# A change to a kernel

A Trainium2 kernel in Tile for eight cores. Each change is traced through the code before it is run; then its result is given, and at the end why.

## The inputs

From the reference program:

~~~python
kernel_name = 'mk_seq_postln_d1_jaxref_r8_02c4b4'
_drawn_inputs = setup_float32
def setup_float32(seed: int=0):
    np.random.seed(seed)
    _w = jnp.asarray
    def _L0_attn_setup():
        import jax, jax.numpy as jnp
        import numpy as np
        DIM = 128
        HEADS = 16
        DIM_HEAD = DIM // HEADS
        LATENT = DIM // 4
        SCALE = DIM_HEAD ** (-0.5)
        key = jax.random.key(0)
        ks = jax.random.split(key, 8)
        B, S = (2, 256)
        init = lambda k, shape, fan_in: jax.random.normal(k, shape, jnp.float32) * fan_in ** (-0.5)
        return {'x': jax.random.normal(ks[0], (B, S, DIM), jnp.float32), 'Wq': init(ks[1], (DIM, DIM), DIM), 'bq': jnp.zeros((DIM,), jnp.float32), 'Wl': init(ks[2], (DIM, LATENT), DIM), 'bl': jnp.zeros((LATENT,), jnp.float32), 'Wk': init(ks[3], (LATENT, DIM), LATENT), 'bk': jnp.zeros((DIM,), jnp.float32), 'Wv': init(ks[4], (LATENT, DIM), LATENT), 'bv': jnp.zeros((DIM,), jnp.float32), 'Wo': init(ks[5], (DIM, DIM), DIM), 'bo': jnp.zeros((DIM,), jnp.float32)}
    _L0_attn_in = _L0_attn_setup()
    def _L0_ffn_setup():
        import jax, jax.numpy as jnp
        import numpy as np
        B, L, H, E, FF, C = (4, 256, 128, 8, 512, 2)
        key = jax.random.key(0)
        ks = jax.random.split(key, 6)
        s = 0.02
        return {'x': jax.random.normal(ks[0], (B, L, H), dtype=jnp.float32), 'Wg': jax.random.normal(ks[1], (H, E), dtype=jnp.float32) * s, 'W1': jax.random.normal(ks[2], (E, H, FF), dtype=jnp.float32) * s, 'b1': jnp.zeros((E, FF), dtype=jnp.float32), 'W2': jax.random.normal(ks[3], (E, FF, H), dtype=jnp.float32) * s, 'b2': jnp.zeros((E, H), dtype=jnp.float32)}
    _L0_ffn_in = _L0_ffn_setup()
    _d = {'L0_attn_x': _L0_attn_in['x'], 'L0_attn_Wq': _L0_attn_in['Wq'], 'L0_attn_bq': _L0_attn_in['bq'], 'L0_attn_Wl': _L0_attn_in['Wl'], 'L0_attn_bl': _L0_attn_in['bl'], 'L0_attn_Wk': _L0_attn_in['Wk'], 'L0_attn_bk': _L0_attn_in['bk'], 'L0_attn_Wv': _L0_attn_in['Wv'], 'L0_attn_bv': _L0_attn_in['bv'], 'L0_attn_Wo': _L0_attn_in['Wo'], 'L0_attn_bo': _L0_attn_in['bo'], 'L0_ffn_Wg': _L0_ffn_in['Wg'], 'L0_ffn_W1': _L0_ffn_in['W1'], 'L0_ffn_b1': _L0_ffn_in['b1'], 'L0_ffn_W2': _L0_ffn_in['W2'], 'L0_ffn_b2': _L0_ffn_in['b2']}
    _x0 = _d['L0_attn_x']
    _d['L0_attn_x'] = jax.random.normal(jax.random.fold_in(jax.random.key(0), 1), (16, 256, 128), dtype=_x0.dtype)
    del _x0
    return _d
def setup_float32(seed=0):
    import zlib
    import numpy as np
    out = dict(_drawn_inputs(seed))
    spreads = {'L0_attn_bq': (0.0, 0.436),
     'L0_attn_bl': (0.0, 0.1),
     'L0_attn_bk': (0.0, 0.8),
     'L0_attn_bv': (0.0, 0.1),
     'L0_attn_bo': (0.0, 0.1),
     'L0_ffn_b1': (0.0, 0.427),
     'L0_ffn_b2': (0.0, 0.1)}
    factors = {}
    for name, (base, spread) in spreads.items():
        noise = np.random.default_rng([zlib.crc32(name.encode()), seed]).standard_normal(out[name].shape)
        drawn = base * np.exp(spread * noise) if base else spread * noise
        out[name] = jnp.asarray(drawn.astype(out[name].dtype))
    for name, factor in factors.items():
        out[name] = (out[name] * factor).astype(out[name].dtype)
    return out
def setup_inputs():
    return {k: jnp.asarray(v).astype(jnp.bfloat16) for k, v in setup_float32(0).items()}
~~~

## The kernel

This version passes the check below.

~~~python
import numpy as np
import ml_dtypes
import concourse.bass as bass
from concourse import mybir
from concourse.libnrt import CoreAddress, get_dma_mask_from_physical, logical_to_physical_core_id
BF16 = mybir.dt.bfloat16
FP16 = mybir.dt.float16
F32 = mybir.dt.float32
ALU = mybir.AluOpType
ACTF = mybir.ActivationFunctionType
AX = mybir.AxisListType
ET = mybir.EngineType
DIM = 128
NH = 16
DH = 8
LAT = 32
E = 8
FF = 512
K_SEL = 1024
EPS = 1e-5
SCALE = DH ** -0.5
NCAND = 16
SAFE = 72.0
NITER = 6
GROUPS = [list(range(8))]
def input_shard_spec():
    return {"L0_attn_x": (("core_a", "core_b", "hbm"), None, None)}
def _consts():
    p = np.arange(128)
    ident = np.eye(128, dtype=np.float32)
    heads = (p[:, None] // DH == p[None, :] // DH).astype(np.float32)
    cbf = heads.astype(ml_dtypes.bfloat16)
    cols = []
    c = p % NCAND
    offs = [2.0 * (c + 1) / 17.0 ** (i + 1) for i in range(NITER)] + [np.zeros(128)]
    cols.append(offs[0] - 1.0)
    for i in range(NITER):
        cols.append(offs[i + 1] - offs[i])
    for i in range(NITER):
        cols += [np.full(128, 2.0 / 17.0 ** (i + 1))] * NCAND
    cf = np.stack(cols, axis=1).astype(np.float32)
    cf = np.concatenate([cf, ident], axis=1).astype(np.float32)
    c16 = (p[:, None] % NCAND == np.arange(NCAND)[None, :]).astype(np.float16)
    return cbf, np.ascontiguousarray(cf), c16
def kernel(tc, ins, outs):
    nc = tc.nc
    out = outs[0]
    x_d = ins["L0_attn_x"]
    cbf_np, cf_np, c16_np = _consts()
    cbf_d = nc.inline_tensor(cbf_np, name="k_cbf")
    cf_d = nc.inline_tensor(cf_np, name="k_cf")
    c16_d = nc.inline_tensor(c16_np, name="k_c16")
    NCF = cf_np.shape[1]
    with tc.sbuf_pool(name="w", bufs=1) as wp, tc.sbuf_pool(name="work", bufs=4) as kp, \
            tc.psum_pool(name="small", bufs=1) as smp, tc.manual_schedule(engines={ET.PE, ET.Activation, ET.DVE, ET.Pool, ET.SP}):
        a2a_in = wp.tile([128, 512], F32, name="a2a_in")
        a2a_out = wp.tile([128, 512], F32, name="a2a_out")
        tau_all = wp.tile([128, 8, 1], F32, name="tau_all")
        o_mine = [wp.tile([128, 2, 128], BF16, name=f"o_mine{b}") for b in range(2)]
        o_all = [wp.tile([128, 8, 256], BF16, name=f"o_all{b}") for b in range(2)]
        with tc.collective(replica_groups=GROUPS, shared_outs=[a2a_out[:], tau_all[:], o_all[0][:], o_all[1][:]],
                           sems=5) as cc:
            s_tau, s_a2a, s_out = cc.sems[0], cc.sems[1:3], cc.sems[3:5]
            x_sb = wp.tile([128, 4, 128], BF16, name="x_sb")
            identt = wp.tile([128, 128], BF16, name="identt")
            ident = identt[:]
            heads = wp.tile([128, 128], BF16, name="heads")
            hm = wp.tile([128, NH], F32, name="hm")
            vmask = wp.tile([128, 4], F32, name="vmask")
            wl = wp.tile([128, 128], BF16, name="wl")
            wq = wp.tile([128, 128], BF16, name="wq")
            wk = wp.tile([128, 128], BF16, name="wk")
            wv = wp.tile([128, 128], BF16, name="wv")
            bl = wp.tile([128, 1], BF16, name="bl")
            bq = wp.tile([128, 1], BF16, name="bq")
            bo = wp.tile([128, 128], BF16, name="bo")
            wo = wp.tile([128, 128], BF16, name="wo")
            cf = wp.tile([128, NCF], F32, name="cf")
            m16 = wp.tile([128, NCAND], FP16, name="m16")
            wg = wp.tile([128, E], BF16, name="wg")
            wg0 = wp.tile([128, E], BF16, name="wg0")
            w1 = wp.tile([128, E, FF], BF16, name="w1")
            w10 = wp.tile([128, E, FF], BF16, name="w10")
            w2 = wp.tile([128, E, 4, 128], BF16, name="w2")
            b2z = wp.tile([128, 4, 128], BF16, name="b2z")
            dum = wp.tile([1, 8], F32, name="dum")
            onesb = wp.tile([128, 128], BF16, name="onesb")
            km = wp.tile([128, 2, 4, 256], BF16, name="km")
            nc.gpsimd.memset(identt[:], 0.0)
            nc.gpsimd.affine_select(out=identt[:], in_=identt[:], pattern=[[-1, 128]], compare_op=ALU.not_equal,
                                    fill=1.0, base=0, channel_multiplier=1)
            nc.vector.memset(onesb[:], 1.0)
            nc.vector.memset(dum[:], 0.0)
            nc.vector.memset(wl[:, LAT:128], 0.0)
            nc.vector.memset(bl[:], 0.0)
            nc.vector.memset(bl[LAT:LAT + 1, :], 1.0)
            nc.vector.memset(wk[:], 0.0)
            nc.vector.memset(wv[:], 0.0)
            nc.vector.memset(hm[:], 1.0)
            nc.vector.memset(km[:, 0], 0.0)
            def xload(eng, b):
                eng.dma_start(out=x_sb[:, 2 * b:2 * b + 2, :], in_=x_d[b].rearrange("(p i) d -> p i d", i=2))
            xload(nc.sync, 0)
            nc.scalar.dma_start(out=wl[:, 0:LAT], in_=ins["L0_attn_Wl"][:, :])
            nc.sync.dma_start(out=wq[:], in_=ins["L0_attn_Wq"][:, :])
            nc.scalar.dma_start(out=bl[0:LAT, :], in_=ins["L0_attn_bl"][:].unsqueeze(1))
            nc.sync.dma_start(out=wk[0:LAT, :], in_=ins["L0_attn_Wk"][:, :])
            nc.sync.dma_start(out=bq[:], in_=ins["L0_attn_bq"][:].unsqueeze(1))
            nc.gpsimd.dma_start(out=wk[LAT:LAT + 1, :], in_=ins["L0_attn_bk"][:].unsqueeze(0))
            xload(nc.sync, 1)
            nc.gpsimd.affine_select(out=hm[:], in_=hm[:], pattern=[[-DH, NH]], compare_op=ALU.is_ge,
                                    fill=0.0, base=0, channel_multiplier=1)
            nc.gpsimd.affine_select(out=hm[:], in_=hm[:], pattern=[[DH, NH]], compare_op=ALU.is_ge,
                                    fill=0.0, base=DH - 1, channel_multiplier=-1)
            nc.gpsimd.dma_start(out=wv[0:LAT, :], in_=ins["L0_attn_Wv"][:, :])
            nc.gpsimd.dma_start(out=wv[LAT:LAT + 1, :], in_=ins["L0_attn_bv"][:].unsqueeze(0))
            C0 = 0
            C1 = C0 + 1 + NITER
            C2 = C1 + NITER * NCAND
            identf = cf[:, C2:C2 + 128]
            nc.scalar.activation(dum[:], dum[:], ACTF.Exp)
            gbh = wp.tile([128, 128], BF16, name="gbh")
            gb = wp.tile([128, 4, E], F32, name="gb")
            mhalf = wp.tile([128, 4], F32, name="mhalf")
            half = wp.tile([128, 1], F32, name="half")
            latT = wp.tile([128, 512], BF16, name="latT")
            vaug = wp.tile([128, 4, NH, DH + 1], BF16, name="vaug")
            ht = wp.tile([128, 4, 128], BF16, name="ht")
            nc.vector.memset(vaug[:, :, :, DH:DH + 1], 1.0)
            nc.vector.memset(ht[:, :, 0:1], 1.0)
            nc.vector.memset(bo[:], 0.0)
            nc.vector.memset(gbh[:], 0.0)
            nc.gpsimd.memset(mhalf[:], -0.5)
            nc.gpsimd.memset(half[:], 0.5)
            nc.gpsimd.memset(km[:, 1], 0.0)
            nc.gpsimd.memset(b2z[:], 0.0)
            nc.gpsimd.memset(w10[0:1, :, :], 0.0)
            nc.sync.dma_start(out=wo[:], in_=ins["L0_attn_Wo"][:, :])
            nc.sync.dma_start(out=bo[0:1, :], in_=ins["L0_attn_bo"][:].unsqueeze(0))
            nc.sync.dma_start(out=cf[:], in_=cf_d[:, :])
            nc.sync.dma_start(out=heads[:], in_=cbf_d[:, :])
            nc.sync.dma_start(out=m16[:], in_=c16_d[:, :])
            nc.sync.dma_start(out=wg[:], in_=ins["L0_ffn_Wg"][:, :])
            nc.sync.dma_start(out=wg0[:], in_=ins["L0_ffn_Wg"][0:1, :].broadcast_to([128, E]))
            W1 = ins["L0_ffn_W1"]
            nc.sync.dma_start(out=w1[0:1, :, :], in_=ins["L0_ffn_b1"][:, :].unsqueeze(0))
            for g in range(2):
                es = slice(4 * g, 4 * g + 4)
                nc.sync.dma_start(out=w1[1:128, es, :], in_=W1[es, 1:128, :].rearrange("e h f -> h e f"))
                nc.sync.dma_start(out=w10[1:128, es, :],
                                  in_=W1[es, 0:1, :].rearrange("e h f -> h e f").broadcast_to([127, 4, FF]))
            for g in range(2):
                es = slice(4 * g, 4 * g + 4)
                nc.sync.dma_start(out=w2[:, es], in_=ins["L0_ffn_W2"][es].rearrange("e (c p) h -> p e c h", p=128))
            for t in range(4):
                nc.sync.dma_start(out=b2z[8 * t:8 * t + 8, t, :], in_=ins["L0_ffn_b2"][:, :])
            xT = wp.tile([128, 512], BF16, name="xT")
            qT = wp.tile([128, 512], BF16, name="qT")
            qm = wp.tile([128, 2, 4, 256], BF16, name="qm")
            hT = wp.tile([128, 4, 128], BF16, name="hT")
            def tok(b):
                return slice(b * 256, (b + 1) * 256)
            pools = {}
            def ps_pool(tag):
                return pools.get(tag, smp)
            def warm(n, tag):
                w_ps = ps_pool(tag).tile([128, 128], F32, name="w_ps", tag=tag)
                for _ in range(n):
                    nc.tensor.matmul(w_ps[:], lhsT=onesb[:], rhs=onesb[:], start=True, stop=True)
            def proj_x(b, tag):
                t_ps = smp.tile([128, 256], BF16, name="t_ps", tag=tag)
                for i in range(2):
                    nc.tensor.transpose(t_ps[:, i * 128:(i + 1) * 128], x_sb[:, 2 * b + i, :], ident)
                nc.vector.tensor_copy(xT[:, tok(b)], t_ps[:])
            def proj_lat(b, tag):
                lat_ps = smp.tile([128, 256], F32, name="lat_ps", tag=tag)
                nc.tensor.matmul(lat_ps[:], lhsT=wl[:], rhs=xT[:, tok(b)], start=True, stop=True)
                nc.vector.tensor_scalar(latT[:, tok(b)], lat_ps[:], bl[:], None, op0=ALU.add)
            def mul_q(b, dst):
                nc.tensor.matmul(dst, lhsT=wq[:], rhs=xT[:, tok(b)], start=True, stop=True)
            def proj_q(b, dst, eng):
                if eng is nc.scalar:
                    nc.scalar.activation(qT[:, tok(b)], dst, ACTF.Identity, bias=bq[:])
                else:
                    nc.vector.tensor_scalar(qT[:, tok(b)], dst, bq[:], None, op0=ALU.add)
            def proj_k(b, dst):
                nc.tensor.matmul(dst, lhsT=wk[:], rhs=latT[:, tok(b)], start=True, stop=True)
            def rows_k(b, src, r, eng):
                rows = slice(32 * r, 32 * r + 32)
                if eng is nc.scalar:
                    nc.scalar.copy(km[rows, b, r, :], src[rows, :])
                else:
                    nc.vector.tensor_copy(km[rows, b, r, :], src[rows, :])
            def mask_q(b, v):
                nc.vector.tensor_scalar(qm[:, b, v, :], qT[:, tok(b)], vmask[:, v:v + 1], None, op0=ALU.mult)
            def proj_v(b, tag):
                v_ps = smp.tile([128, 2, 128], F32, name="v_ps", tag=tag)
                for i in range(2):
                    t = 2 * b + i
                    nc.tensor.matmul(v_ps[:, i, :], lhsT=latT[:, t * 128:(t + 1) * 128], rhs=wv[:],
                                     start=True, stop=True)
                nc.vector.tensor_copy(vaug[:, 2 * b:2 * b + 2, :, 0:DH],
                                      v_ps[:].rearrange("p t (h d) -> p t h d", h=NH))
            UNITS = [(b, jb, rp, vp) for b in range(2) for rp in range(2) for vp in range(2) for jb in range(2)]
            s_tiles, p_tiles, pvs = {}, {}, {}
            def scores(g):
                b, jb, rp, vp = UNITS[g]
                s_ps = bigp.tile([128, 2, 2, 256], F32, name="s_ps", tag="bg")
                s_tiles[g] = s_ps
                for ri in range(2):
                    nc.tensor.matmul(s_ps[:, ri], lhsT=km[:, b, 2 * rp + ri, jb * 128:(jb + 1) * 128],
                                     rhs=qm[:, b, 2 * vp:2 * vp + 2, :], start=True, stop=True)
            def expo(g):
                pt = kp.tile([128, 2, 2, 256], BF16, name="pt")
                p_tiles[g] = pt
                nc.scalar.activation(pt[:], s_tiles.pop(g)[:], ACTF.Exp, scale=SCALE)
            def pvmul(g):
                b, jb, rp, vp = UNITS[g]
                blk = 2 * b + jb
                first = g % 8 == 0
                if first:
                    pvs[b] = smp.tile([128, 2, NH, DH + 1], F32, name="pv", tag="B" if b == 0 else "A")
                pv, pt = pvs[b], p_tiles.pop(g)
                for ri in range(2):
                    for vi in range(2):
                        h = 4 * (2 * rp + ri) + 2 * vp + vi
                        for ib in range(2):
                            nc.tensor.matmul(pv[:, ib, h, :], lhsT=pt[:, ri, vi, ib * 128:(ib + 1) * 128],
                                             rhs=vaug[:, blk, h, :], start=first, stop=(jb == 1),
                                             skip_group_check=True)
                            first = False
            ats, ys, mvs, rss, bnd_ps = {}, {}, {}, {}, {}
            at_all = wp.tile([128, 2, 2, 128], BF16, name="at_all")
            def att_norm(b, rp, n=1):
                pv, H2 = pvs[b], n * NH // 2
                hs = slice(rp * NH // 2, rp * NH // 2 + H2)
                rec = kp.tile([128, 2, H2], F32, name="rec")
                nc.vector.reciprocal(rec[:], pv[:, :, hs, DH])
                nc.vector.tensor_tensor(at_all[:, b].rearrange("p i (h d) -> p i h d", h=NH)[:, :, hs, :],
                                        pv[:, :, hs, 0:DH],
                                        rec[:].unsqueeze(3).broadcast_to([128, 2, H2, DH]), op=ALU.mult)
            def att_res(b, tag):
                yx = ps_pool(tag).tile([128, 272], F32, name="y_ps", tag=tag)
                bnd_ps[b] = yx
                y_ps = yx[:, 0:256].rearrange("p (i d) -> p i d", i=2)
                ys[b] = y_ps
                for i in range(2):
                    nc.tensor.matmul(y_ps[:, i, :], lhsT=ident, rhs=x_sb[:, 2 * b + i, :], start=(i == 0), stop=False,
                                     skip_group_check=True)
                    nc.tensor.matmul(y_ps[:, i, :], lhsT=onesb[:], rhs=bo[:], start=False, stop=False,
                                     skip_group_check=True)
            def att_T(b, tag):
                aT_ps = ps_pool(tag).tile([128, 2, 128], BF16, name="aT_ps", tag=tag)
                for i in range(2):
                    nc.tensor.transpose(aT_ps[:, i, :], at_all[:, b, i, :], ident)
                aT = kp.tile([128, 2, 128], BF16, name="aT")
                nc.vector.tensor_copy(aT[:], aT_ps[:])
                ats[b] = aT
            def att_out(b):
                aT = ats.pop(b)
                for i in range(2):
                    nc.tensor.matmul(ys[b][:, i, :], lhsT=aT[:, i, :], rhs=wo[:], start=False, stop=True,
                                     skip_group_check=True)
            def ln_stats(src, key):
                st = kp.tile([128, 2, 6], F32, name="st")
                mv = kp.tile([128, 2, 2], F32, name="mv")
                for i in range(2):
                    nc.vector.bn_stats(st[:, i, :], src[:, i, :])
                for i in range(2):
                    nc.vector.bn_aggr(mv[:, i, :], st[:, i, :])
                ve = kp.tile([128, 2], F32, name="ve")
                nc.vector.tensor_scalar(ve[:], mv[:, :, 1], EPS, None, op0=ALU.add)
                rs = kp.tile([128, 2], F32, name="rs")
                nc.gpsimd.tensor_tensor(rs[:], ve[:], mhalf[:, 0:2], op=ALU.pow)
                mvs[key], rss[key] = mv, rs
            def att_ht(b):
                for i in range(2):
                    nc.vector.tensor_scalar(ht[:, 2 * b + i, 1:128], ys[b][:, i, 1:128], mvs[b][:, i, 0:1],
                                            rss[b][:, i:i + 1], op0=ALU.subtract, op1=ALU.mult)
            h0 = wp.tile([128, 4], BF16, name="h0")
            def att_h0(b):
                for i in range(2):
                    nc.vector.tensor_scalar(h0[:, 2 * b + i:2 * b + i + 1], ys[b][:, i, 0:1], mvs[b][:, i, 0:1],
                                            rss[b][:, i:i + 1], op0=ALU.subtract, op1=ALU.mult)
            def put_h0(b):
                nc.gpsimd.tensor_copy(ht[:, 2 * b:2 * b + 2, 0], h0[:, 2 * b:2 * b + 2])
            def ht_T(b, tag):
                hT_ps = ps_pool(tag).tile([128, 2, 128], BF16, name="hT_ps", tag=tag)
                for i in range(2):
                    nc.tensor.transpose(hT_ps[:, i, :], ht[:, 2 * b + i, :], ident)
                nc.vector.tensor_copy(hT[:, 2 * b:2 * b + 2, :], hT_ps[:])
            hTf = hT[:].rearrange("p t k -> p (t k)")
            def logits(b, tag):
                l_ps = ps_pool(tag).tile([128, 256], F32, name="l_ps", tag=tag)
                nc.tensor.matmul(l_ps[:], lhsT=wgr[:].rearrange("p e c -> p (e c)"), rhs=hTf[:, tok(b)],
                                 start=True, stop=True)
                nc.vector.tensor_copy(a2a_in[:, tok(b)], l_ps[:])
            lt = wp.tile([128, 4, E], F32, name="lt")
            lts = {}
            def logits_T(t):
                if t == 0:
                    lts[0] = smp.tile([128, 4, E], F32, name="lt_ps", tag="B")
                nc.tensor.matmul(lts[0][:, t, :], lhsT=a2a_in[:, t * 128:(t + 1) * 128],
                                 rhs=identf.rearrange("p (e c) -> p e c", c=NCAND)[:, :, 0],
                                 start=True, stop=True)
                if t == 3:
                    nc.vector.tensor_copy(lt[:], lts[0][:])
            wgp = wp.tile([128, E], BF16, name="wgp")
            wgr = wp.tile([128, E, NCAND], BF16, name="wgr")
            w1p = wp.tile([128, E, FF], BF16, name="w1p")
            sq = wp.tile([128, E], BF16, name="sq")
            bnd2 = wp.tile([128, 1], F32, name="bnd2")
            bnd = wp.tile([128, 1], F32, name="bnd")
            off = wp.tile([128, 1 + NITER], F32, name="off")
            stp = wp.tile([128, NITER, NCAND + 1], F32, name="stp")
            def prep_gate():
                nc.vector.tensor_sub(wgp[:], wg[:], wg0[:])
                nc.vector.tensor_copy(wgr[:], wgp[:].unsqueeze(2).broadcast_to([128, E, NCAND]))
                nc.vector.tensor_mul(sq[:], wg[:], wg[:])
            def prep_norm():
                nrm = bnd_ps[0][:, 264:264 + E]
                nc.tensor.matmul(nrm, lhsT=onesb[:], rhs=sq[:], start=False, stop=True, skip_group_check=True)
                nc.vector.tensor_reduce(bnd2[:], nrm, axis=AX.X, op=ALU.max)
                nc.vector.tensor_scalar(bnd2[:], bnd2[:], 128.0 * 1.05, 1e-12, op0=ALU.mult, op1=ALU.add)
                nc.gpsimd.tensor_tensor(bnd[:], bnd2[:], half[:], op=ALU.pow)
            def prep_steps():
                nc.vector.tensor_scalar(off[:], cf[:, C0:C1], bnd[:], None, op0=ALU.mult)
                nc.vector.tensor_scalar(stp[:, :, 0:NCAND], cf[:, C1:C2].rearrange("p (i c) -> p i c", c=NCAND),
                                        bnd[:], None, op0=ALU.mult)
            def prep_w1(e):
                nc.gpsimd.tensor_sub(w1p[:, e, :], w1[:, e, :], w10[:, e, :])
            FU = [(b, e) for b in range(2) for e in range(E)]
            u_tiles, h_tiles, y2s = {}, {}, {}
            ysb = wp.tile([128, E, 4, 128], BF16, name="ysb")
            def ffn1(f, half_):
                b, e = FU[f]
                if half_ == 0:
                    u_tiles[f] = fp.tile([128, 4, 256], F32, name="u_ps", tag="u")
                for c in (2 * half_, 2 * half_ + 1):
                    nc.tensor.matmul(u_tiles[f][:, c, :], lhsT=w1p[:, e, c * 128:(c + 1) * 128], rhs=hTf[:, tok(b)],
                                     start=True, stop=True)
            def gelu(f):
                hid = kp.tile([128, 4, 256], BF16, name="hid")
                h_tiles[f] = hid
                nc.scalar.activation(hid[:], u_tiles.pop(f)[:], ACTF.Gelu)
            def ffn2(f, i):
                b, e = FU[f]
                if i == 0:
                    y2s[f] = fp.tile([128, 2, 128], F32, name="y2", tag="y2")
                hid = h_tiles[f]
                for c in range(4):
                    nc.tensor.matmul(y2s[f][:, i, :], lhsT=hid[:, c, i * 128:(i + 1) * 128], rhs=w2[:, e, c, :],
                                     start=(c == 0), stop=(c == 3))
            def ffn_ev(f):
                b, e = FU[f]
                y2 = y2s.pop(f)
                if f in GATED - GATED_ACT:
                    for i in range(2):
                        nc.vector.tensor_scalar(ysb[:, e, 2 * b + i, :], y2[:, i, :], gb[:, 2 * b + i, e:e + 1],
                                                None, op0=ALU.mult)
                elif f in GATED:
                    for i in range(2):
                        nc.scalar.activation(ysb[:, e, 2 * b + i, :], y2[:, i, :], ACTF.Copy,
                                             scale=gb[:, 2 * b + i, e:e + 1])
                elif f % 4 == 3:
                    nc.scalar.copy(ysb[:, e, 2 * b:2 * b + 2, :], y2[:])
                else:
                    nc.vector.tensor_copy(ysb[:, e, 2 * b:2 * b + 2, :], y2[:])
            cmp = wp.tile([128, 512], FP16, name="cmp")
            srch = {"cand": off[:, 0:1]}
            def send_logits(b):
                inc = cc.remote_dma_broadcast_einops(a2a_out[:, tok(b)], a2a_in[:, tok(b)], remote_sem=s_a2a[b],
                                                     rearrange="R (S c) f -> S (R c) f")
                cc.wait_inc(s_a2a[b], inc, acquire=[a2a_out[:, tok(b)]])
            def search_init():
                n_ps = smp.tile([128, NCAND + 1], F32, name="n_ps", tag="A")
                nc.vector.memset(n_ps[:, NCAND:NCAND + 1], 1e9)
                srch["n"] = n_ps
            def search_first(b):
                if b == 0:
                    srch["cnt2"] = kp.tile([128, 2], FP16, name="cnt2")
                with nc.allow_low_precision(reason="counts up to 512 are exact in fp16"):
                    nc.vector.tensor_scalar(cmp[:, tok(b)], a2a_out[:, tok(b)], srch["cand"], 0.0, op0=ALU.is_ge,
                                            op1=ALU.add, accum_out=srch["cnt2"][:, b:b + 1])
                if b == 0:
                    nc.vector.tensor_add(stp[:, 0, NCAND:NCAND + 1], srch["cand"], off[:, 1:2])
            def search_count(it):
                cnt = kp.tile([128, 1], FP16, name="cnt")
                with nc.allow_low_precision(reason="counts up to 512 are exact in fp16"):
                    nc.vector.tensor_scalar(cmp[:], a2a_out[:], srch["cand"], 0.0, op0=ALU.is_ge, op1=ALU.add,
                                            accum_out=cnt[:])
                srch["cnt"] = cnt
                nc.vector.tensor_add(stp[:, it, NCAND:NCAND + 1], srch["cand"], off[:, it + 1:it + 2])
            def search_sum(it):
                parts = [srch["cnt2"][:, 0:1], srch["cnt2"][:, 1:2]] if it == 0 else [srch["cnt"][:]]
                for k, c in enumerate(parts):
                    nc.tensor.matmul(srch["n"][:, 0:NCAND], lhsT=c.broadcast_to([128, 128]), rhs=m16[:],
                                     start=(k == 0), stop=(k == len(parts) - 1))
            def search_update(it):
                ge = kp.tile([128, NCAND + 1], F32, name="ge")
                cand = kp.tile([128, 1], F32, name="cand")
                nc.vector.scalar_tensor_tensor(ge[:], srch["n"][:], float(K_SEL) - 0.5, stp[:, it, :],
                                               op0=ALU.is_ge, op1=ALU.mult, accum_out=cand[:])
                srch["cand"] = cand[:]
            def search_send():
                inc = cc.remote_dma_broadcast_einops(tau_all[:], srch["cand"], remote_sem=s_tau,
                                                     repeat="R p f -> S p R f")
                cc.wait_inc(s_tau, inc, acquire=[tau_all[:]])
            sg = wp.tile([128, 4, E], F32, name="sg")
            gT = wp.tile([128, 128], BF16, name="gT")
            zs = {}
            def gate_sig():
                nc.scalar.activation(sg[:], lt[:], ACTF.Tanh, scale=0.5)
                nc.vector.tensor_scalar(sg[:], sg[:], 0.5, 0.5, op0=ALU.mult, op1=ALU.add)
            def gates():
                gm = wp.tile([128, 4, E], F32, name="gm")
                nc.vector.tensor_tensor(gm[:], lt[:], tau_all[:].rearrange("p r f -> p (r f)").unsqueeze(1).broadcast_to([128, 4, E]), op=ALU.is_ge)
                nc.vector.tensor_tensor(gb[:], gm[:], sg[:], op=ALU.mult)
                nc.gpsimd.tensor_copy(gbh[:, 0:32].rearrange("p (t e) -> p t e", e=E), gb[:])
            def gates_T():
                gT_ps = smp.tile([128, 128], BF16, name="gT_ps", tag="A")
                nc.tensor.transpose(gT_ps[:], gbh[:], ident)
                nc.vector.tensor_copy(gT[:], gT_ps[:])
            dgs = {}
            def diag(t, e, eng):
                dg = dgp.tile([128, 128], BF16, name="dg", tag=f"dg{t}_{e}")
                dgs[t, e] = dg
                if eng == "v":
                    nc.vector.tensor_scalar(dg[:], ident, gb[:, t, e:e + 1], None, op0=ALU.mult)
                elif eng == "p":
                    nc.gpsimd.tensor_scalar(dg[:], ident, gb[:, t, e:e + 1], 1.0, op0=ALU.mult, op1=ALU.mult)
                else:
                    nc.scalar.activation(dg[:], ident, ACTF.Copy, scale=gb[:, t, e:e + 1])
            def comb_start(b, tag):
                z_ps = smp.tile([128, 2, 128], F32, name="z_ps", tag=tag)
                zs[b] = z_ps
                for i in range(2):
                    t = 2 * b + i
                    nc.tensor.matmul(z_ps[:, i, :], lhsT=ident, rhs=ht[:, t, :], start=(i == 0), stop=False,
                                     skip_group_check=True)
                    nc.tensor.matmul(z_ps[:, i, :], lhsT=gT[:], rhs=b2z[:, t, :], start=False, stop=False,
                                     skip_group_check=True)
            def comb(b, i, e, last):
                t = 2 * b + i
                lhsT = ident if 8 * b + e in GATED else dgs[t, e][:]
                nc.tensor.matmul(zs[b][:, i, :], lhsT=lhsT, rhs=ysb[:, e, t, :], start=False, stop=last,
                                 skip_group_check=True)
            nbs = {}
            def final_bias(b):
                nm = kp.tile([128, 2], F32, name="nm")
                nc.vector.tensor_scalar(nm[:], mvs[2 + b][:, :, 0], -1.0, None, op0=ALU.mult)
                nb = kp.tile([128, 2], F32, name="nb")
                nc.gpsimd.tensor_tensor(nb[:], nm[:], rss[2 + b][:], op=ALU.mult)
                nbs[b] = nb
            def final(b, i, on_act):
                z, mv, rs = zs[b], mvs[2 + b], rss[2 + b]
                if on_act:
                    nc.scalar.activation(o_mine[b][:, i, :], z[:, i, :], ACTF.Identity, scale=rs[:, i:i + 1],
                                         bias=nbs[b][:, i:i + 1])
                else:
                    nc.vector.tensor_scalar(o_mine[b][:, i, :], z[:, i, :], mv[:, i, 0:1], rs[:, i:i + 1],
                                            op0=ALU.subtract, op1=ALU.mult)
            def phys(arm, r):
                return logical_to_physical_core_id(arm.logical - arm.logical % 8 + r, arm.node_id_4)
            def deliver(b):
                ov = out[:, :, :].rearrange("(r b) (p i) d -> b p r (i d)", r=8, b=2, i=2)[b]
                mine = o_mine[b][:].rearrange("p t h -> p (t h)")
                engines = [ET.Pool, ET.SP] if b == 0 else [ET.Pool, ET.SP, ET.Activation]
                for arm in tc.SwitchCoreId(engines, n=512):
                    me = arm.logical % 8
                    if me == 0:
                        inc = sum(get_dma_mask_from_physical(phys(arm, r), phys(arm, 0)).bit_count()
                                  for r in range(1, 8))
                        if b == 0:
                            nc.sync.dma_start(out=ov[:, 0], in_=mine)
                            cc.wait_inc(s_out[b], inc, acquire=[o_all[b][:]])
                            nc.sync.dma_start(out=ov[:, 1:8], in_=o_all[b][:, 1:8])
                        else:
                            nc.scalar.dma_start(out=ov[:, 0], in_=mine)
                            cc.wait_inc(s_out[b], inc, acquire=[o_all[b][:]])
                            nc.sync.dma_start(out=ov[:, 1:5], in_=o_all[b][:, 1:5])
                            nc.scalar.dma_start(out=ov[:, 5:8], in_=o_all[b][:, 5:8])
                    else:
                        to = CoreAddress.from_physical(phys(arm, 0))
                        cc.remote_dma(o_all[b][:, me, :], mine, remote_sem=s_out[b], pid=to.pnc, routing_id=to.rid,
                                      dma_engine_mask=get_dma_mask_from_physical(phys(arm, me), phys(arm, 0)))
            mk = wp.tile([128, 2], F32, name="mk")
            flag = wp.tile([1, 1], mybir.dt.int32, name="flag")
            def k_max(b, src):
                nc.vector.tensor_reduce(mk[:, b:b + 1], src, axis=AX.X, op=ALU.max, apply_absolute_value=True)
            prod = wp.tile([128, 1], BF16, name="prod")
            overs = wp.tile([128, 1], BF16, name="overs")
            def bound_prod():
                mq = wp.tile([128, 1], F32, name="mq")
                nc.vector.tensor_reduce(mq[:], qT[:], axis=AX.X, op=ALU.max, apply_absolute_value=True)
                nc.vector.scalar_tensor_tensor(prod[:], mk[:, 0:1], mk[:, 1:2], mq[:], op0=ALU.max, op1=ALU.mult)
            def bound_heads():
                hs = bnd_ps[0][:, 256:257]
                nc.tensor.matmul(hs, lhsT=heads[:], rhs=prod[:], start=False, stop=True, skip_group_check=True)
                nc.vector.tensor_scalar(overs[:], hs, SAFE / SCALE, None, op0=ALU.is_gt)
            def bound_flag():
                n_over = bnd_ps[0][0:1, 258:259]
                nc.tensor.matmul(n_over, lhsT=overs[:], rhs=onesb[:, 0:1], start=False, stop=True,
                                 skip_group_check=True)
                nc.vector.tensor_copy(flag[:], n_over)
            def attention_max():
                with tc.For_i(0, 2, 1) as b, tc.For_i(0, 2, 1) as i, tc.For_i(0, 4, 1) as r:
                    s_ps = bigp.tile([128, 4, 256], F32, name="sx_ps", tag="bg")
                    for v in range(4):
                        nc.tensor.matmul(s_ps[:, v, :],
                                         lhsT=qm[:].rearrange("p b v t -> p (b v t)")[
                                             :, bass.ds(b * 1024 + i * 128 + v * 256, 128)],
                                         rhs=km[:].rearrange("p b r t -> p (b r t)")[
                                             :, bass.ds(b * 1024 + r * 256, 256)], start=True, stop=True)
                    nm = xp.tile([128, 4], F32, name="nm")
                    nc.vector.tensor_reduce(nm[:], s_ps[:], axis=AX.X, op=ALU.max)
                    nc.vector.tensor_scalar(nm[:], nm[:], -SCALE, None, op0=ALU.mult)
                    px = xp.tile([128, 4, 256], BF16, name="px")
                    for v in range(4):
                        nc.scalar.activation(px[:, v, :], s_ps[:, v, :], ACTF.Exp, scale=SCALE, bias=nm[:, v:v + 1])
                    t_ps = bigp.tile([128, 8, 128], BF16, name="tx_ps", tag="bg")
                    for k in range(8):
                        nc.tensor.transpose(t_ps[:, k, :], px[:, k // 2, (k % 2) * 128:(k % 2 + 1) * 128], ident)
                    pT = xp.tile([128, 8, 128], BF16, name="pT")
                    nc.vector.tensor_copy(pT[:], t_ps[:])
                    o_ps = bigp.tile([128, 4, DH + 1], F32, name="ox_ps", tag="bg")
                    D1 = DH + 1
                    for k in range(8):
                        nc.tensor.matmul(o_ps[:, k // 2, :], lhsT=pT[:, k, :],
                                         rhs=vaug[:].rearrange("p t h d -> p (t h d)")[
                                             :, bass.ds(b * (2 * NH * D1) + r * (4 * D1)
                                                        + ((k % 2) * NH + k // 2) * D1, D1)],
                                         start=(k % 2 == 0), stop=(k % 2 == 1))
                    nc.vector.tensor_copy(
                        pvs[1][:].rearrange("p i h d -> p (i h d)")[
                            :, bass.ds(i * (NH * D1) + r * (4 * D1), 4 * D1)].rearrange("p (h d) -> p h d", d=D1),
                        o_ps[:])
                    rx = xp.tile([128, 4], F32, name="rx")
                    nc.vector.reciprocal(rx[:], o_ps[:, :, DH])
                    nc.vector.tensor_tensor(
                        at_all[:].rearrange("p b i f -> p (b i f)")[
                            :, bass.ds(b * 256 + i * 128 + r * 32, 32)].rearrange("p (h d) -> p h d", d=DH),
                        o_ps[:, :, 0:DH], rx[:].unsqueeze(2).broadcast_to([128, 4, DH]), op=ALU.mult)
            with tc.psum_pool(name="big", bufs=3) as bigp:
                pools["bg"] = bigp
                warm(16, "B")
                proj_x(0, "A")
                q0 = bigp.tile([128, 256], F32, name="q0", tag="bg")
                k0 = bigp.tile([128, 256], F32, name="k0", tag="bg")
                warm(4, "B")
                proj_lat(0, "A")
                nc.vector.tensor_reduce(vmask[:], hm[:].rearrange("p (r v) -> p v r", v=4), axis=AX.X, op=ALU.add)
                mul_q(0, q0[:])
                proj_q(0, q0[:], nc.scalar)
                warm(4, "B")
                proj_k(0, k0[:])
                rows_k(0, k0, 0, nc.scalar)
                rows_k(0, k0, 1, nc.scalar)
                mask_q(0, 0)
                mask_q(0, 1)
                warm(7, "B")
                scores(0)
                scores(1)
                rows_k(0, k0, 2, nc.vector)
                rows_k(0, k0, 3, nc.vector)
                mask_q(0, 2)
                mask_q(0, 3)
                k_max(0, k0[:])
                proj_v(0, "A")
                proj_x(1, "B")
                qk1 = {}
                def side(g):
                    if g == 0:
                        proj_lat(1, "A")
                    elif g == 1:
                        t = smp.tile([128, 2, 256], F32, name="qk1", tag="A")
                        qk1["k"] = t[:, 1, :]
                        mul_q(1, t[:, 0, :])
                        proj_k(1, t[:, 1, :])
                        proj_q(1, t[:, 0, :], nc.vector)
                        for v in range(2):
                            mask_q(1, v)
                        for r in range(2):
                            rows_k(1, t[:, 1, :], r, nc.vector)
                    elif g == 2:
                        for r in range(2, 4):
                            rows_k(1, qk1["k"], r, nc.vector)
                        k_max(1, qk1["k"])
                        for v in range(2, 4):
                            mask_q(1, v)
                    elif g == 5:
                        proj_v(1, "A")
                        bound_prod()
                        prep_w1(0)
                        prep_w1(1)
                        prep_w1(2)
                    elif g == 6:
                        prep_gate()
                    elif g == 7:
                        att_norm(0, 0, 2)
                    elif g == 8:
                        att_T(0, "B")
                    elif g == 9:
                        att_res(0, "B")
                        att_out(0)
                        bound_heads()
                        ln_stats(ys[0], 0)
                    elif g == 10:
                        prep_norm()
                        bound_flag()
                        prep_w1(3)
                    elif g == 11:
                        att_norm(1, 0)
                        att_ht(0)
                        att_h0(0)
                        prep_steps()
                        prep_w1(4)
                    elif g == 13:
                        warm(4, "bg")
                        ht_T(0, "bg")
                    elif g == 14:
                        warm(8, "bg")
                    elif g == 15:
                        att_res(1, "B")
                for g in range(16):
                    expo(g)
                    if g + 2 < 16:
                        scores(g + 2)
                    pvmul(g)
                    side(g)
                    if g == 13:
                        over = nc.values_load(flag[:], engines=[ET.PE, ET.Activation, ET.DVE, ET.Pool, ET.SP])
                with tc.sbuf_pool(name="xp", bufs=2) as xp:
                    with tc.If(over != 0, preferred_fallthrough_block=False):
                        attention_max()
                        att_T(0, "bg")
                        att_res(0, "bg")
                        att_out(0)
                        ln_stats(ys[0], 0)
                        att_ht(0)
                        att_h0(0)
                        ht_T(0, "bg")
            with tc.psum_pool(name="ffn", bufs=2, reuse_waits="tile") as fp, tc.sbuf_pool(name="dgp", bufs=1) as dgp:
                nc.scalar.activation(dum[:], dum[:], ACTF.Gelu)
                GATED = {13, 14, 15}
                GATED_ACT = {13, 14, 15}
                ev = []
                def at(t, fn, *a):
                    ev.append((t, len(ev), fn, a))
                T0, TF = 3.3, 1.07
                at(-1, att_norm, 1, 1)
                at(0.8, att_T, 1, "A")
                at(0.9, ffn1, 0, 0)
                at(1.1, ffn1, 0, 1)
                at(1.5, att_out, 1)
                at(1.6, ffn1, 1, 0)
                at(1.8, ffn1, 1, 1)
                at(1.6, ln_stats, ys, 1)
                at(2.1, logits, 0, "A")
                at(3.0, send_logits, 0)
                at(3.3, att_ht, 1)
                at(4.7, ht_T, 1, "A")
                at(5.2, logits, 1, "A")
                at(5.5, send_logits, 1)
                at(5.55, search_first, 0)
                at(3.31, att_h0, 1)
                at(5.45, put_h0, 0)
                at(5.45, put_h0, 1)
                at(5.51, search_init)
                at(2.1, prep_w1, 5)
                at(2.2, prep_w1, 6)
                at(2.3, prep_w1, 7)
                for t in range(4):
                    at(8.6 + 1.5 * t, logits_T, t)
                at(14.2, gate_sig)
                TS, TI = 7.75, 1.5
                at(TS, search_first, 1)
                for it in range(NITER):
                    if it:
                        at(TS + TI * it, search_count, it)
                    at(TS + TI * it + .74, search_sum, it)
                    at(TS + TI * it + 1.15, search_update, it)
                TE = TS + TI * NITER
                at(TE, search_send)
                TG = TE + 1.2
                at(TG, gates)
                for f in range(16):
                    base = T0 + TF * f
                    at(base - 1.0, gelu, f)
                    if f + 2 < 16:
                        at(base, ffn1, f + 2, 0)
                        at(base + .26, ffn1, f + 2, 1)
                    at(base + .53, ffn2, f, 0)
                    at(base + .79, ffn2, f, 1)
                    at(base + (1.4 if f % 4 == 3 or f in GATED_ACT else 1.1), ffn_ev, f)
                def diags(b, e0, e1, engs):
                    k = 0
                    for e in range(e0, e1):
                        if 8 * b + e in GATED:
                            continue
                        for i in range(2):
                            diag(2 * b + i, e, engs[k % len(engs)])
                            k += 1
                def combine(b, e, last=False):
                    for i in range(2):
                        comb(b, i, e, last)
                at(TG + .3, diags, 0, 0, 1, "v")
                at(TG + .31, diags, 0, 1, 8, "vpv")
                at(TG + .4, gates_T)
                TC = T0 + TF * 15 + .7
                at(TC, comb_start, 0, "A")
                for k, e in enumerate(range(8)):
                    at(TC + .1 * k, combine, 0, e, k == 7)
                TZ = TC + 1
                at(TC, diags, 1, 0, 3, "vp")
                at(TC + .6, diags, 1, 3, 5, "aapa")
                at(TZ, ln_stats, zs, 0)
                at(TZ, final_bias, 0)
                at(TZ, comb_start, 1, "B")
                for k, e in enumerate([0, 1, 5, 6, 2, 3, 4, 7]):
                    at(TZ + .1 + .05 * k, combine, 1, e, k == 7)
                at(TZ + .9, final, 0, 0, True)
                at(TZ + 1.05, final, 0, 1, True)
                at(TZ + 1.1, deliver, 0)
                at(TZ + 1.2, ln_stats, zs, 1)
                at(TZ + 1.3, final_bias, 1)
                at(TZ + 2.3, final, 1, 0, False)
                at(TZ + 2.3, final, 1, 1, True)
                ev.sort(key=lambda q: (q[0], q[1]))
                for _, _, fn, a in ev:
                    if fn is ln_stats:
                        a = (a[0][a[1]], a[1] + (2 if a[0] is zs else 0))
                    fn(*a)
                deliver(1)
~~~

## The check

Each version is built for the chip and then run in the instruction-level simulator with its race detector on. The run must end, and the outputs must be finite and agree with the reference within bounds. A version can fail by a data race, a semaphore race, a deadlock, NaN or inf, wrong values, a read of memory that it has not written, or a refusal by the build. The simulator fills memory that was never written with NaN and refuses most reads of bytes that still belong to an earlier tile. Tile gives a tile its slot at its first write; tiles of one tag take their slots in the order in which the code first writes them, while other ready work may be reordered; a deadlock over slots is found when the kernel is built.

## Change 1, to the kernel above

~~~diff
--- before.py
+++ after.py
@@ -32,7 +32,7 @@
     cbf = heads.astype(ml_dtypes.bfloat16)
     cols = []
     c = p % NCAND
-    offs = [2.0 * (c + 1) / 17.0 ** (i + 1) for i in range(NITER)] + [np.zeros(128)]
+    offs = [2.0 * (c + 1) / 17.0 ** (i + 1) for i in range(NITER)] + [np.full(128, -(2.0 ** -20))]
     cols.append(offs[0] - 1.0)
     for i in range(NITER):
         cols.append(offs[i + 1] - offs[i])
@@ -268,9 +268,9 @@
                     nc.vector.bn_stats(st[:, i, :], src[:, i, :])
                 for i in range(2):
                     nc.vector.bn_aggr(mv[:, i, :], st[:, i, :])
+                rs = kp.tile([128, 2], F32, name="rs")
                 ve = kp.tile([128, 2], F32, name="ve")
                 nc.vector.tensor_scalar(ve[:], mv[:, :, 1], EPS, None, op0=ALU.add)
-                rs = kp.tile([128, 2], F32, name="rs")
                 nc.gpsimd.tensor_tensor(rs[:], ve[:], mhalf[:, 0:2], op=ALU.pow)
                 mvs[key], rss[key] = mv, rs
             def att_ht(b):
@@ -297,13 +297,12 @@
                 nc.vector.tensor_copy(a2a_in[:, tok(b)], l_ps[:])
             lt = wp.tile([128, 4, E], F32, name="lt")
             lts = {}
-            def logits_T(t):
-                if t == 0:
+            def logits_T(b):
+                if b == 0:
                     lts[0] = smp.tile([128, 4, E], F32, name="lt_ps", tag="B")
-                nc.tensor.matmul(lts[0][:, t, :], lhsT=a2a_in[:, t * 128:(t + 1) * 128],
-                                 rhs=identf.rearrange("p (e c) -> p e c", c=NCAND)[:, :, 0],
-                                 start=True, stop=True)
-                if t == 3:
+                for t in (2 * b, 2 * b + 1):
+                    nc.tensor.matmul(lts[0][:, t, :], lhsT=hT[:, t, :], rhs=wgp[:], start=True, stop=True)
+                if b == 1:
                     nc.vector.tensor_copy(lt[:], lts[0][:])
             wgp = wp.tile([128, E], BF16, name="wgp")
             wgr = wp.tile([128, E, NCAND], BF16, name="wgr")
@@ -354,15 +353,11 @@
             def ffn_ev(f):
                 b, e = FU[f]
                 y2 = y2s.pop(f)
-                if f in GATED - GATED_ACT:
-                    for i in range(2):
-                        nc.vector.tensor_scalar(ysb[:, e, 2 * b + i, :], y2[:, i, :], gb[:, 2 * b + i, e:e + 1],
-                                                None, op0=ALU.mult)
-                elif f in GATED:
+                if f in GATED:
                     for i in range(2):
                         nc.scalar.activation(ysb[:, e, 2 * b + i, :], y2[:, i, :], ACTF.Copy,
                                              scale=gb[:, 2 * b + i, e:e + 1])
-                elif f % 4 == 3:
+                elif f in EV_ACT:
                     nc.scalar.copy(ysb[:, e, 2 * b:2 * b + 2, :], y2[:])
                 else:
                     nc.vector.tensor_copy(ysb[:, e, 2 * b:2 * b + 2, :], y2[:])
@@ -435,10 +430,11 @@
                 z_ps = smp.tile([128, 2, 128], F32, name="z_ps", tag=tag)
                 zs[b] = z_ps
                 for i in range(2):
-                    t = 2 * b + i
-                    nc.tensor.matmul(z_ps[:, i, :], lhsT=ident, rhs=ht[:, t, :], start=(i == 0), stop=False,
+                    nc.tensor.matmul(z_ps[:, i, :], lhsT=ident, rhs=ht[:, 2 * b + i, :], start=(i == 0), stop=False,
                                      skip_group_check=True)
-                    nc.tensor.matmul(z_ps[:, i, :], lhsT=gT[:], rhs=b2z[:, t, :], start=False, stop=False,
+            def comb_bias(b):
+                for i in range(2):
+                    nc.tensor.matmul(zs[b][:, i, :], lhsT=gT[:], rhs=b2z[:, 2 * b + i, :], start=False, stop=False,
                                      skip_group_check=True)
             def comb(b, i, e, last):
                 t = 2 * b + i
@@ -616,10 +612,10 @@
                         prep_steps()
                         prep_w1(4)
                     elif g == 13:
-                        warm(4, "bg")
+                        warm(6, "bg")
                         ht_T(0, "bg")
                     elif g == 14:
-                        warm(8, "bg")
+                        warm(4, "bg")
                     elif g == 15:
                         att_res(1, "B")
                 for g in range(16):
@@ -643,11 +639,11 @@
             with tc.psum_pool(name="ffn", bufs=2, reuse_waits="tile") as fp, tc.sbuf_pool(name="dgp", bufs=1) as dgp:
                 nc.scalar.activation(dum[:], dum[:], ACTF.Gelu)
                 GATED = {13, 14, 15}
-                GATED_ACT = {13, 14, 15}
+                EV_ACT = {3, 7, 11, 12, 13, 14, 15}
                 ev = []
                 def at(t, fn, *a):
                     ev.append((t, len(ev), fn, a))
-                T0, TF = 3.3, 1.07
+                T0, TF = 3.3, 1.08
                 at(-1, att_norm, 1, 1)
                 at(0.8, att_T, 1, "A")
                 at(0.9, ffn1, 0, 0)
@@ -662,7 +658,7 @@
                 at(4.7, ht_T, 1, "A")
                 at(5.2, logits, 1, "A")
                 at(5.5, send_logits, 1)
-                at(5.55, search_first, 0)
+                at(5.45, search_first, 0)
                 at(3.31, att_h0, 1)
                 at(5.45, put_h0, 0)
                 at(5.45, put_h0, 1)
@@ -670,8 +666,8 @@
                 at(2.1, prep_w1, 5)
                 at(2.2, prep_w1, 6)
                 at(2.3, prep_w1, 7)
-                for t in range(4):
-                    at(8.6 + 1.5 * t, logits_T, t)
+                at(9.5, logits_T, 0)
+                at(11.0, logits_T, 1)
                 at(14.2, gate_sig)
                 TS, TI = 7.75, 1.5
                 at(TS, search_first, 1)
@@ -692,7 +688,7 @@
                         at(base + .26, ffn1, f + 2, 1)
                     at(base + .53, ffn2, f, 0)
                     at(base + .79, ffn2, f, 1)
-                    at(base + (1.4 if f % 4 == 3 or f in GATED_ACT else 1.1), ffn_ev, f)
+                    at(base + (1.4 if f in EV_ACT else 1.6 if f == 0 else 1.1), ffn_ev, f)
                 def diags(b, e0, e1, engs):
                     k = 0
                     for e in range(e0, e1):
@@ -704,20 +700,23 @@
                 def combine(b, e, last=False):
                     for i in range(2):
                         comb(b, i, e, last)
-                at(TG + .3, diags, 0, 0, 1, "v")
-                at(TG + .31, diags, 0, 1, 8, "vpv")
-                at(TG + .4, gates_T)
-                TC = T0 + TF * 15 + .7
-                at(TC, comb_start, 0, "A")
+                at(TG + .3, diags, 0, 0, 3, "vpv")
+                at(TG + .35, gates_T)
+                at(TG + .4, diags, 0, 3, 8, "vpv")
+                TC = T0 + TF * 15 + .5
+                at(TG, comb_start, 1, "B")
+                at(TC - .05, comb_start, 0, "A")
                 for k, e in enumerate(range(8)):
                     at(TC + .1 * k, combine, 0, e, k == 7)
+                at(TC + .25, comb_bias, 0)
                 TZ = TC + 1
-                at(TC, diags, 1, 0, 3, "vp")
-                at(TC + .6, diags, 1, 3, 5, "aapa")
+                at(TC, diags, 1, 0, 3, "vpvpvv")
+                at(TC + .5, diags, 1, 3, 4, "ap")
                 at(TZ, ln_stats, zs, 0)
                 at(TZ, final_bias, 0)
-                at(TZ, comb_start, 1, "B")
-                for k, e in enumerate([0, 1, 5, 6, 2, 3, 4, 7]):
+                at(TZ, comb_bias, 1)
+                at(TZ + .05, diags, 1, 4, 5, "a")
+                for k, e in enumerate([0, 1, 5, 6, 2, 3, 7, 4]):
                     at(TZ + .1 + .05 * k, combine, 1, e, k == 7)
                 at(TZ + .9, final, 0, 0, True)
                 at(TZ + 1.05, final, 0, 1, True)
~~~

### Trace

1. The hunks in order.
- `_consts`: the last `offs` entry goes from zeros to -2^-20; reaches column 6 of the first block of `cf`, then `off[:, 6]`, `cand`, `tau_all`.
- `ln_stats`: the `rs` tile call moves above `ve`; pool `kp`, 4 slots.
- `logits_T`: takes b, multiplies `hT[:, t, :]` by `wgp`; PSUM tag "B".
- `ffn_ev`: the DVE gated branch goes; `EV_ACT` selects the ACT copy.
- `comb_start` loses its bias matmuls; new `comb_bias`.
- `warm` counts become 6 and 4, tag "bg".
- `GATED_ACT` becomes `EV_ACT`, which adds f=12; TF 1.08.
- `search_first(0)` moves to 5.45; `logits_T` to 9.5 and 11.0; `ffn_ev(0)` to base+1.6.
- Tail: `diags` regrouped, TC moved, `comb_start(1,"B")` at TG, combine order of b=1 ends in 7, 4.

2. The offset constant. Does -2^-20 leak into earlier trips? `cols` holds `offs[0]-1` and the differences `offs[i+1]-offs[i]`. Only i=5 sees the new entry: -2^-20 - 2(c+1)/17^6. `prep_steps` scales it by `bnd`. `search_count(5)` puts `cand + off[:, 6]` into `stp[:, 5, 16]`, and `search_update(5)` always keeps that column because n there is 1e9. So the final candidate is the old one minus `bnd`·2^-20, equal for all 16 candidates. Trips 0 and 3 use columns 1 and 4, unchanged.

3. How large is that slack? A gate column has norm about 0.02·sqrt(128)=0.226, so `bnd` is about 0.226·sqrt(134.4)=2.6 and the slack about 2.5e-6. The last search step is 2/17^6·2.6, about 2.2e-7. Could an unwanted token pass `is_ge`? With 4096 tokens of spread 0.226 the density near the upper quartile is about 5700 per unit, so 0.014 extra tokens per expert, near 0.11 over eight. Even one would alter a single token by one borderline expert. A small residual risk to values.

4. Does the slack cover the new logits? Old `lt` was a selected copy of `a2a_in`, the same bits the search counted. New `lt_ps[tok, e]` sums `hT[k, tok]·wgp[k, e]`, the same bf16 products as in `logits`, where `wgr` is a copy of `wgp`. Only the fp32 summation order can differ, an error of about 1e-7 for logits below 1. The slack of 2.5e-6 is larger, so tokens selected by the search stay selected.

5. Shapes of the new matmul: lhsT [128, 128] bf16, rhs [128, 8] bf16, both in SBUF, output [128, 8] fp32 in PSUM. Row 0 of `hT` is 1, from `ht[:, :, 0:1]`; row 0 of `wgp` is `wg[0]-wg0`, which is 0, as in `logits`. Both halves of `hT` exist: `ht_T(0,"bg")` at g=13 (again inside the If), `ht_T(1,"A")` at 4.7. Does `put_h0` spoil it? It writes `ht` at 5.45, not `hT`. No later write of `hT` is printed.

6. The bank of `lt_ps`. Each of four matmuls has `start=True` on its own 8 columns. The Trainium skill's PSUM page says first_mm clears bits, not data, over the bank; each group is one matmul, so the earlier columns survive. t=0,1 at 9.5, t=2,3 at 11.0, then `if b == 1` copies all four to `lt`. `gate_sig` at 14.2 and `gates` at 17.95 read it afterwards.

7. Tag "B" has one slot. First writes: `y_ps` of `att_res(1,"B")`, `lt_ps` at 9.5, `z_ps` of b=1 at TG. TG = 7.75+9+1.2 = 17.95. Last reads of `ys[1]` are `att_ht` 3.3 and `att_h0` 3.31; the last read of `lt_ps` is the DVE copy at 11.0. Every release precedes the next first write in issue order, so no slot cycle arises here.

8. Tag "A": `n_ps` ends with `search_update(5)` at 16.4; `gT_ps` at 18.3; TC = 3.3+16.2+.5 = 20.0, so `z_ps` of b=0 is first written at 19.95. The `gT` copy sits beside its transpose. No early claim.

9. Does splitting `comb_start` break accumulation? For b=1, i=0 carries `start=True` at 17.95 and i=1 has start False onto cleared bits, which overwrites. `comb_bias(1)` at 21.0 adds with set bits before the combines from 21.1. For b=0: start 19.95, combines from 20.0, bias 20.25, final combine 20.7. Both biases precede their `last`, and `gT` was written at 18.3. `ht` column 0 was replaced at 5.45. Nothing else claims the bank in between, since the slot is held until `final`. Each sum has the same terms.

10. Is every diagonal made before use? b=0: e 0..2 at 18.25, 3..7 at 18.35, used from 20.0. b=1: e 0..2 at 20.0, e 3 at 20.5, e 4 at 21.05; 5, 6, 7 skipped as 13, 14, 15 in `GATED`. Combine e=4 comes at 21.45, so `dgs[t, 4]` exists. It has k=7 and carries `last`. Tags `dg{t}_{e}` are each made once. Engine letters only pick forms the passing version already issues, with `ident` and `gb` in SBUF.

11. Evacuations. f=0: base 3.3, at 4.9; `y2` has 2 slots and `ffn2(2,0)` comes at 5.99, after it. f=12: base 16.26, ACT copy at 17.66, before `ffn2(14,0)` at 18.95. f=13: base 17.34, ACT at 18.74, after `gates` at 17.95 has written `gb`; `ffn2(15,0)` is at 20.03. f=15 at 20.9, and combine e=7 is at 21.4. Could PE stall for ever behind f=13? Its `gb` needs tau, whose last PE work is `search_sum(5)` at 15.99, earlier on that queue. No cycle.

12. `search_first(0)` at 5.45 now precedes `send_logits(1)` at 5.5. It reads `a2a_out[:, tok(0)]`, whose `cc.wait_inc(s_a2a[0], ...)` with acquire was issued at 3.0. Can the DVE wait block another core's batch 0 send? Each core's send at 3.0 takes its data from `logits(0)` at 2.1, and nothing it needs comes after `search_first(0)`. The `a2a_in` copy for batch 1, at 5.2, is ahead of it on DVE, so batch 1 can still leave. The semaphores are separate per batch.

13. The remainder. `rs` gets its slot at its first write, still after `ve`; the tile call's position changes nothing. Warm counts only repeat matmuls into an unread tile. The removed DVE branch was empty, since `GATED - GATED_ACT` had no members. `ln_stats` on `zs` at 21.0 and 22.2 finds both keys, set at 19.95 and 17.95.

14. Weighing: no race, slot cycle or unwritten read was found. The riskiest access is the recomputed `lt` compared with a threshold searched on other sums, closed by `np.full(128, -(2.0 ** -20))`. What remains is a chance extra token from that slack, or an unseen builder check. The forecast is a pass.

Verdict before the run: it passes the check (chance of passing: 89 in 100).

### Result

The version passed the check.

## Why change 1 passed

A near version deadlocked:

~~~text
concourse.bass_interp.DeadlockException: Deadlock detected!
Tile gT_ps_1087 (needed by I-1088, InstMatmult from kernel.py::417) is waiting for a slot of tag 'A' of pool 'small' (bufs=1); all of that tag's slots are held by z_ps_1068.
If the tiles on a line above must be live at the same time, raise bufs= for their tag or give some of them another tag.
Core 0, ins I-1089, InstTensorCopy from kernel.py::418 deadlocked waiting for instruction I-1088, InstMatmult from kernel.py::417 to complete in instruction I-1089
Core 0, ins I-1091, InstTensorScalarPtr from kernel.py::424 deadlocked waiting for instruction I-1089, InstTensorCopy from kernel.py::418 to start in instruction I-1091
[cut]
~~~

From that version to this one:

~~~diff
--- before.py
+++ after.py
@@ -706,5 +706,5 @@
                 TC = T0 + TF * 15 + .5
                 at(TG, comb_start, 1, "B")
-                at(TG + .1, comb_start, 0, "A")
+                at(TC - .05, comb_start, 0, "A")
                 for k, e in enumerate(range(8)):
                     at(TC + .1 * k, combine, 0, e, k == 7)
~~~

The place that could most easily break is tag "A" of pool `small`, which has one slot (`bufs=1`). `gT_ps` and batch 0's `z_ps` both use it.

The change takes the `gT` matmuls out of `comb_start` into `comb_bias`, so `comb_start` no longer reads `gT` and can come before `gates_T` where its tile and `gT_ps` share no slot. Batch 0's call does not come before it: `at(TG + .35, gates_T)` falls at 18.3 and `at(TC - .05, comb_start, 0, "A")` at 19.95. `gT_ps` is written, copied to `gT` and released before `z_ps` takes the slot.

The near version had `at(TG + .1, comb_start, 0, "A")`, 18.05. `z_ps` then took "A" first and keeps it until `ln_stats` and `final` have read it. Its sum needs `comb_bias(0)`, which reads `gT`, which comes from `gT_ps`, which needs "A". The message says so: `gT_ps_1087` waits for a slot of tag 'A' held by `z_ps_1068`, and the copy I-1089 waits for the matmult I-1088.

The rule is in the check's text: a slot goes at first write, in code order, and a deadlock over it is found at build. The message shows one case of it. Batch 1's early `comb_start` at 17.95 is harmless, since it uses "B" and `gT_ps` does not.

On a chip. No chip run of this version is shown, and a pass in the simulator leaves that open.

The trace in hindsight. Step 8 decided it: `search_update(5)` at 16.4, `gT_ps` at 18.3, `z_ps` at 19.95, ending "No early claim." It did not write out the cycle that an earlier claim would make, and step 14 instead called the recomputed `lt` the riskiest access.

The times recount: TG = 7.75 + 9 + 1.2 = 17.95, TC = 3.3 + 16.2 + .5 = 20.0.

Step 3's 0.11 extra tokens and step 4's "error of about 1e-7" are estimates. The pass shows only that this run's values stayed within the bounds, not how the new sums round. Step 14's "unseen builder check" is settled for this build.

To carry over. When an accumulation's start is split from a term that reads another tile, and both PSUM tiles share a one-slot tag, check that the term's tile is written and copied out before the accumulator's first write.
